# Rotated, normalised multi-head attention with bias and mask, then feed-forward

A Trainium2 kernel in raw Bass, and a series of changes to it. Each change is traced through the code, then its result is given.

The kernel rotates and normalises the input tokens, splits queries and keys into bf16 parts, and runs attention over four batches of 64 units, each unit holding one head and one tile of 128 query rows. For each unit the tensor engine computes scores into `bank_s`, the vector engine adds the bias from `ring` and takes the row maximum, the tensor engine turns the shifted scores, and the scalar engine applies the exponential. The sync engine streams the bias through the four slots of `ring`, and Pool adds the mask in place for three of every four heads, while the tensor engine adds it for head `ON_PE`. Slices of the next batch's projections and output projections of the previous batch share `bank_m` at fixed units of the loop. Counting semaphores order all engines, and a feed-forward stage follows the last batch.

## The inputs

The reference program's inputs, by name, type and shape:

~~~text
x: float32 [4, 512, 256]
condB_theta: float32 [4]
condB_phi: float32 [4]
itok_B_34_63: int32 [4]
fside_Bx16xSxS_0: float32 [4, 16, 512, 512]
mask_Bx1xSxS_bk0: bool [4, 1, 512, 512]
L1_cond_W_ada: float32 [256, 512]
L1_cond_b_ada: float32 [512]
L1_cond_Wq: float32 [256, 256]
L1_cond_bq: float32 [256]
L1_cond_Wk: float32 [256, 256]
L1_cond_bk: float32 [256]
L1_cond_Wv: float32 [256, 256]
L1_cond_bv: float32 [256]
L1_cond_Wo: float32 [256, 256]
L1_cond_bo: float32 [256]
L1_cond_W1: float32 [256, 1024]
L1_cond_b1: float32 [1024]
L1_cond_W2: float32 [1024, 256]
L1_cond_b2: float32 [256]
L1_cond_g2: float32 [256]
L1_cond_beta2: float32 [256]
~~~

## The kernel

This version passes the check below. Parts that the changes do not touch are left out, as marked.

~~~python
from contextlib import ExitStack
import math
import numpy as np
import concourse.bass as bass
from concourse import mybir
F32 = mybir.dt.float32
BF16 = mybir.dt.bfloat16
I32 = mybir.dt.int32
U8 = mybir.dt.uint8
U32 = mybir.dt.uint32
ALU = mybir.AluOpType
ACT = mybir.ActivationFunctionType
B, S, D, H, DH, F = 4, 512, 256, 16, 16, 1024
P = 128
NT = S // P
TILES = B * NT
NC = D // P
NF = F // P
QUADS = H // 4
HALF = 2 * P
HALVES = 2 * QUADS
UNITS = 8 * HALVES
LOADS = UNITS // 4
RING = 4
NSB = 4
NSC = 8
LEAD = 3
VW = 32
ONE = DH
EPS = 1e-5
MASKED = -1e30
LOWEST = -3.0e38
INV_2PI = 1.0 / (2.0 * math.pi)
ROUND = 12582912.0
TWO_PI_A = 6.28125
TWO_PI_B = float(np.float32(np.round((2.0 * math.pi - TWO_PI_A) * 2**22) / 2**22))
TWO_PI_C = 2.0 * math.pi - TWO_PI_A - TWO_PI_B
PI_IN = 3.1415925
TERMS = [(0, 0), (0, 1), (1, 0), (1, 1), (0, 2), (2, 0)]
ROWS = len(TERMS) * DH
MOVES = 2
STORES = []
for term, (of_q, of_k) in enumerate(TERMS):
    STORES += [(of_q, term, 0, 4)] if of_q == of_k else [(of_q, term, 0, 2), (of_k, term, 2, 4)]
SIN_E, COS_E, COS_T, SIN_T, COS_P, SIN_P, ANGLES = 0, 4, 8, 12, 16, 20, 24
C_ID, C_FREQ, C_TURN, C_PHASE, C_ALL = 0, P, P + 1, P + 1 + 24, P + 1 + 48
SLICE_AT = [12, 23, 29, 35]
OUT_AT = [7, 18]
PV_AT, COPY_AT, CTX_TURN_AT, DENOM_AT, DIVIDE_AT = 6, 8, 11, 14, 14
V_COPY_AT = 9
QK_BIAS_AT, CAST_AT, SLICE_V_AT, V_BIAS_AT, RESIDUAL_AT = 4, 3, 4, 6, 5
STORE_AT, STACK_AT = 46, 53
ON_PE = 3
POOL_MASKS = 3 * HALVES
def constants():
    c = np.zeros((P, C_ALL), np.float32)
    c[:, C_ID:C_ID + P] = np.eye(P, dtype=np.float32)
    step = np.float32(-math.log(10000.0) / (P - 1))
    c[:, C_FREQ] = np.exp(np.arange(P, dtype=np.float32) * step)
    for at in (COS_E, COS_T, COS_P):
        c[:, C_TURN + at:C_TURN + at + 4] = 0.25
        c[:, C_PHASE + at:C_PHASE + at + 4] = math.pi / 2
    return c
def rotate_then_attend_then_feed_forward(nc, x, theta, phi, timestep, bias, mask, w_ada, b_ada, wq, bq, wk, bk,
                                         wv, bv, wo, bo, w1, b1, w2, b2, g2, beta2, const, out):
    ctx = ExitStack()
    with ctx:
        def sb(name, shape, dt=F32):
            return ctx.enter_context(nc.sbuf_tensor(name, shape, dt))
        def sem(name):
            return ctx.enter_context(nc.semaphore(name))
        term_rows = nc.dram_tensor("term_rows", (4, P, len(TERMS), S), BF16, kind="Internal").ap()
        bank_s = [ctx.enter_context(nc.psum_tensor(f"bank_s{i}", [P, S], F32)) for i in range(NSB)]
        bank_t = [ctx.enter_context(nc.psum_tensor(f"bank_t{i}", [P, S], F32)) for i in range(2)]
        bank_c = ctx.enter_context(nc.psum_tensor("bank_c", [P, S], F32))
        bank_m = ctx.enter_context(nc.psum_tensor("bank_m", [P, S], F32))
        pair = [bank_c, bank_m]
        bank_ctx = bank_c[:, 0:HALF]
        bank_ctx_t = bank_c[:, HALF:2 * HALF]
        ring = sb("ring", [P, RING, 2, 2, S])
        probs = sb("probs", [P, 2, 4, NT, HALF])
        scores = sb("scores", [P, NSC, S])
        stack_q = sb("stack_q", [ROWS, 2, 4, S], BF16)
        stack_k = sb("stack_k", [ROWS, 2, 4, S], BF16)
        parts = sb("parts", [P, 3, 4, S], BF16)
        qk_full = sb("qk_full", [P, 4, P])
        qk_rest = sb("qk_rest", [P, 4, P])
        x_now = sb("x_now", [P, 2, D])
        xT = sb("xT", [P, 2, NC, P])
        X = sb("X", [P, TILES, D])
        V = sb("V", [P, NT, H, VW])
# ... lines 92 to 100 left out
        w_o = sb("w_o", [P, NC, D])
        b_qk = sb("b_qk", [P, 4])
        bv_row = sb("bv_row", [P, D])
        bo_row = sb("bo_row", [P, D])
        b2_row = sb("b2_row", [P, D])
        b1_col = sb("b1_col", [P, NF])
        g2_col = sb("g2_col", [P, NC])
        beta2_col = sb("beta2_col", [P, NC])
        eps = sb("eps", [P, 1])
        pool_spare = sb("pool_spare", [P, RING])
        dve_spare = sb("dve_spare", [P, 2])
        t_int = sb("t_int", [P, B], I32)
        angle = sb("angle", [P, ANGLES])
        turns = sb("turns", [P, ANGLES])
        sincos = sb("sincos", [P, ANGLES])
        minus = sb("minus", [P, ANGLES])
        emb = sb("emb", [P, 8])
        stats = sb("stats", [P, TILES, 6])
        meanvar = sb("meanvar", [P, TILES, 2])
# ... lines 120 to 142 left out
        yb = flat[:, 2048:3072].rearrange("p (t d) -> p t d", t=NT)
        o_sb = flat[:, 4096:6144].rearrange("p (a t d) -> p a t d", a=2, t=NT)
        angles_in = sem("angles_in")
        x_in = [sem(f"x_in{b}") for b in range(B)]
        mask_in = sem("mask_in")
        ada_in = sem("ada_in")
        proj_in = sem("proj_in")
        rows_in = sem("rows_in")
        ffn_in = sem("ffn_in")
        bias_in = [sem(f"bias_in{i}") for i in range(RING)]
        stored = sem("stored")
        stacked = [sem(f"stacked{i}") for i in range(2)]
        out_in = [sem(f"out_in{i}") for i in range(2)]
        ready = sem("ready")
        angle_step = sem("angle_step")
        sin_done = sem("sin_done")
        silu_done = sem("silu_done")
        wide_done = sem("wide_done")
        emb_done = sem("emb_done")
# ... lines 162 to 209 left out
        o_done = sem("o_done")
        FREE_S, FREE_SC, FREE_T, FREE_P, FREE_C, FREE_R, FREE_G, FREE_1 = NSB, NSC, 2, 2, 1, 2, 4, 1
        def unit(u):
            blk, j, q = u // 8, u % 8 // 2, u % 2
            return blk, j, 2 * (blk % 2) + q
        def block_at(u, after):
            return (u - after) // 8 - 1 if (u - after) % 8 == 0 else None
        def left_over(after):
            return [of for of in range(HALVES) if 8 * (of + 1) + after >= UNITS]
        def by_act(u):
            return u % 4 == 3
        def ff_bank(f):
            return (bank_t + bank_s[2:4])[f % 4]
        block = ctx.enter_context(nc.Block())
        def await_all(eng, *pairs):
            pairs = [(s, n if isinstance(n, int) else eng.snap(n)) for s, n in pairs]
            for s, n in pairs:
                eng.wait_ge(s, n)
        def stack(eng, b, g, first=False):
            through = [] if first else [(qk_done, b * UNITS + 16 * (g - 1))]
            in_dram = [(stored, b * (16 * len(STORES)) + 16 * len(STORES))] if g == 0 else []
            await_all(eng, *through, *in_dram)
            r = 64 * (g % 2)
            for dst, m in ((stack_q, g // 2), (stack_k, 2 + g // 2)):
                eng.dma_start(dst[:, g % 2, :, :], term_rows[m, r:r + 64].rearrange("(h d) s n -> (d s) h n", h=4))\
                    .then_inc(stacked[g % 2], 16)
        def store_parts(eng, b):
            eng.wait_ge(rest2, NT * (b + 1))
            eng.wait_ge(cast2, NT * (b + 1))
            if not isinstance(b, int) or b > 0:
                for i in range(2):
                    eng.wait_ge(stacked[i], b * (2 * MOVES * 16))
            for part, term, lo, hi in STORES:
                eng.dma_start(term_rows[lo:hi, :, term, :].rearrange("m p n -> p m n"), parts[:, part, lo:hi, :]).then_inc(stored, 16)
        @block.sync
        def _(sp):
            sp.dma_start(cst[:, :], const).then_inc(angles_in, 16)
            for src, at in ((timestep, None), (theta, COS_T), (theta, SIN_T), (phi, COS_P), (phi, SIN_P)):
                dst = t_int[:, :] if at is None else angle[:, at:at + B]
                sp.dma_start(dst, src.rearrange("(o b) -> o b", o=1).broadcast_to([P, B])).then_inc(angles_in, 16)
            sp.dma_start(x_raw[:, 0:NT, :], x[0].rearrange("(t p) d -> p t d", p=P)).then_inc(x_in[0], 16)
            sp.dma_start(w_ada_sb, w_ada.rearrange("(c p) n -> p c n", p=P)).then_inc(ada_in, 16)
            sp.dma_start(b_ada_row, b_ada.rearrange("(o n) -> o n", o=1).broadcast_to([P, 2 * D])).then_inc(ada_in, 16)
            for w, at in ((wq, 0), (wk, D)):
                sp.dma_start(w_qk[:, :, at:at + D], w.rearrange("(c p) n -> p c n", p=P)).then_inc(proj_in, 16)
            sp.dma_start(w_v[:, :, :], wv.rearrange("(c p) n -> p c n", p=P)).then_inc(proj_in, 16)
            sp.dma_start(w_o[:, :, :], wo.rearrange("(c p) n -> p c n", p=P)).then_inc(proj_in, 16)
            for v, at in ((bq, 0), (bk, 2)):
                sp.dma_start(b_qk[:, at:at + 2], v).then_inc(proj_in, 16)
            sp.dma_start(mask_words.rearrange("p (t k) -> p t k", t=TILES), mask.rearrange("b o (t p) k -> p (b o t) k", p=P)).then_inc(mask_in, 16)
            for b in range(1, B):
                sp.dma_start(x_raw[:, NT * b:NT * b + NT, :], x[b].rearrange("(t p) d -> p t d", p=P)).then_inc(x_in[b], 16)
            for v, row in ((bv, bv_row), (bo, bo_row), (b2, b2_row)):
                sp.dma_start(row[:, :], v.rearrange("(o n) -> o n", o=1).broadcast_to([P, D])).then_inc(rows_in, 16)
            sp.dma_start(b1_col[:, :], b1).then_inc(rows_in, 16)
            sp.dma_start(g2_col[:, :], g2).then_inc(rows_in, 16)
            sp.dma_start(beta2_col[:, :], beta2).then_inc(rows_in, 16)
            def load_bias(b, c, first=False):
                if not first:
                    sp.wait_ge(summed, b * UNITS + 4 * (c - RING) + 4 + FREE_S)
                blk, h = c // 2, 4 * (c // 4) + 2 * (c % 2)
                q0 = HALF * (blk % 2)
                src = bias[b] if first else bias[bass.ds(b, 1)].rearrange("o h q k -> (o h) q k")
                for i in range(2):
                    sp.dma_start(ring[:, c % RING, i, :, :], src[h + i, q0:q0 + HALF, :].rearrange("(t p) k -> p t k", p=P))\
                        .then_inc(bias_in[c % RING], 16)
            for c in range(RING):
                load_bias(0, c, first=True)
            store_parts(sp, 0)
            stack(sp, 0, 0, first=True)
            stack(sp, 0, 1, first=True)
            def batch(b, last):
                for c in range(RING, LOADS + RING):
                    if c < LOADS:
                        load_bias(b, c)
                    elif not last:
                        load_bias(b + 1, c - LOADS)
                    if c == 6:
                        stack(sp, b, 2)
                    if c == 10:
                        stack(sp, b, 3)
                if not last:
                    stack(sp, b + 1, 1)
            with sp.Fori(0, B - 1) as b:
                batch(b, False)
            batch(B - 1, True)
            sp.wait_ge(summed, B * UNITS + FREE_S)
            sp.dma_start(w1_sb, w1.rearrange("(c p) f -> p c f", p=P)).then_inc(ffn_in, 16)
            sp.dma_start(w2_sb, w2.rearrange("(c p) d -> p c d", p=P)).then_inc(ffn_in, 16)
            for b in range(B):
                for t in range(NT):
                    sp.wait_ge(o_done, NT * b + t + 1 + FREE_1)
                    sp.dma_start(out[b, P * t:P * t + P, :], o_sb[:, b % 2, t, :]).then_inc(out_in[b % 2], 16)
            for i in range(2):
                sp.wait_ge(out_in[i], 16 * TILES // 2)
        @block.gpsimd
        def _(pool):
            pool.memset(eps[:, :], EPS).then_inc(ready, 1)
            pool.memset(V[:, :, :, :], 0.0).then_inc(ready, 1)
            pool.wait_ge(ready, 2)
            pool.memset(V[:, :, :, ONE:ONE + 1], 1.0).then_inc(ready, 1)
            pool.wait_ge(angles_in, 16 * 6)
            pool.tensor_copy(ident_half[:, :], ident).then_inc(ready, 1)
            def mask_bias(b, c, h):
                if h == 0:
                    pool.wait_ge(bias_in[c % RING], (b * (LOADS // RING) + c // RING + 1) * 32)
                    pool.tensor_tensor(pool_spare[:, c % RING:c % RING + 1], eps[:, :], eps[:, :], ALU.add)
                q = 2 * (c // 2 % 2)
                src = ring[:, c % RING, h, :, :]
                pool.tensor_tensor(src, src, mask_add[:, bass.ds(b * NT + q, 2), :], ALU.add).then_inc(masked, 1)
            def first_rest(s, t):
                pool.wait_ge(qk_out, s + 1)
                pool.wait_ge(cast1, s + 1)
                pool.wait_ge(cast2, s)
                pool.wait_ge(rest2, s)
                pool.tensor_tensor(qk_rest[:, :, :], qk_full[:, :, :], parts[:, 0, :, P * t:P * t + P], ALU.subtract)\
                    .then_inc(rest1, 1)
            def second_rest(s, t):
                pool.wait_ge(rest1, s + 1)
                pool.wait_ge(cast2, s + 1)
                pool.tensor_tensor(parts[:, 2, :, P * t:P * t + P], qk_rest[:, :, :], parts[:, 1, :, P * t:P * t + P],
                                   ALU.subtract).then_inc(rest2, 1)
            def mask_load(b, c):
                for h in range(2):
                    if 2 * (c % 2) + h != ON_PE:
                        mask_bias(b, c, h)
            pool.wait_ge(mask_done, 1)
            for c in range(2):
                mask_load(0, c)
            for t in range(NT):
                first_rest(t, t)
                second_rest(t, t)
            pool.wait_ge(mask_done, 2)
            def batch(b, last):
                for c in range(2, LOADS + 2):
                    if c < LOADS:
                        mask_load(b, c)
                    elif not last:
                        mask_load(b + 1, c - LOADS)
                    for t, at in enumerate(SLICE_AT):
                        if not last:
                            if c == at // 4 + 3:
                                first_rest((b + 1) * NT + t, t)
                            if c == at // 4 + 4:
                                second_rest((b + 1) * NT + t, t)
            with pool.Fori(0, B - 1) as b:
                batch(b, False)
            batch(B - 1, True)
            pool.wait_ge(rows_in, 16 * 6)
            with pool.Fori(0, B) as b:
                pool.wait_ge(y_done, B * 2 + FREE_1)
                pool.wait_ge(o_done, b * NT + FREE_1)
                pool.tensor_tensor(yb, X[:, bass.ds(b * NT, NT), :],
                                   b2_row[:, :].rearrange("p (o d) -> p o d", o=1).broadcast_to([P, NT, D]),
                                   ALU.add).then_inc(yb_done, 1)
        @block.scalar
        def _(act):
# ... lines 367 to 370 left out
            def cosines(b):
                act.wait_ge(x_in[b], 16)
                for pair, at in ((0, COS_T), (2, COS_P)):
                    src, dst = (v[:, NT * b:NT * b + NT, :].rearrange("p t (n e) -> p (t n) e", e=4)[:, :, pair:pair + 2]
                                for v in (x_raw, X))
                    act.activation(dst, src, ACT.Copy, scale=sincos[:, at + b:at + b + 1]).then_inc(cos_part, 1)
            def deviations(lo, hi):
                act.wait_ge(aggr_done, hi)
                act.activation(sd[:, lo:hi], meanvar[:, lo:hi, 1], ACT.Sqrt, bias=eps[:, 0:1]).then_inc(sd_done, 1)
            def masks(lo, hi):
                act.activation(mask_add[:, lo:hi, :], mask_raw[:, lo:hi, :], ACT.Copy, scale=MASKED).then_inc(mask_done, 1)
            cosines(0)
            act.wait_ge(ready, 1)
# ... lines 384 to 387 left out
            def copy_x(s, t):
                if not isinstance(s, int) or s > 1:
                    act.wait_ge(x_turned, s - 1)
                src = X[:, bass.ds(s, 1), :].rearrange("p o d -> p (o d)")
                act.activation(x_now[:, t % 2, :], src, ACT.Copy).then_inc(x_copied, 1)
            def copy_xT(s, t, bank):
                act.wait_ge(x_turned, s + 1)
                if not isinstance(s, int) or s > 1:
                    act.wait_ge(v_proj, s - 1)
                act.activation(xT[:, t % 2, :, :], bank[:, 0:NC * P].rearrange("p (c n) -> p c n", c=NC), ACT.Copy)\
                    .then_inc(xT_out, 1)
            def cast_first(s, t, b, first=False):
                act.wait_ge(qk_out, s + 1)
                if t == 0 and not first:
                    act.wait_ge(stored, b * (16 * len(STORES)))
                act.activation(parts[:, 0, :, P * t:P * t + P], qk_full[:, :, :], ACT.Copy).then_inc(cast1, 1)
            def cast_second(s, t):
                act.wait_ge(rest1, s + 1)
                act.activation(parts[:, 1, :, P * t:P * t + P], qk_rest[:, :, :], ACT.Copy).then_inc(cast2, 1)
            act.wait_ge(normed, NT)
            for t in range(2):
# ... lines 409 to 423 left out
            masks(NT, TILES)
            def shift_act(b, u):
                act.wait_ge(summed, b * UNITS + u + 1 + FREE_S)
                act.activation(scores[:, u % NSC, :], scores[:, u % NSC, :], ACT.Identity, scale=-1.0,
                               bias=row_max[:, u % NSC:u % NSC + 1]).then_inc(shifted_act, 1)
            def exp(b, u):
                blk, j, q = unit(u)
                if u % 8 == 0:
                    act.wait_ge(pv_done, b * HALVES + blk - 2 + 1 + FREE_P)
                act.wait_ge(turned, b * UNITS + u + 1 + FREE_SC)
                act.activation(probs[:, blk % 2, j, :, P * (q % 2):P * (q % 2) + P],
                               bank_t[u % 2][:, :].rearrange("p (k q) -> p k q", k=NT), ACT.Exp,
                               scale=-1.0 if by_act(u) else 1.0).then_inc(exped, 1)
            def copy_ctx(b, blk):
                act.wait_ge(pv_done, b * HALVES + blk + 1 + FREE_P)
                act.wait_ge(ctx_turned, b * HALVES + blk - 2 + 1 + FREE_R)
                act.activation(ctx_raw[:, blk % 2, :], bank_ctx, ACT.Copy).then_inc(ctx_out, 1)
            def copy_back(b, i):
                act.wait_ge(back_turned, b * 2 + i + 1 + FREE_1)
                act.wait_ge(wo_done, b * 2 + FREE_1)
                act.activation(ctxT[:, :, HALF * i:HALF * i + HALF],
                               bank_m[:, :].rearrange("p (c n) -> p c n", c=NC), ACT.Copy).then_inc(back_out, 1)
            def batch(b, first, last):
                for u in range(UNITS):
                    if u + 2 < UNITS and by_act(u + 2):
                        shift_act(b, u + 2)
                    exp(b, u)
                    of = block_at(u, COPY_AT)
                    if of is not None and of >= 0:
                        copy_ctx(b, of)
                    elif of is not None and not first:
                        copy_ctx(b - 1, HALVES + of)
                    if u == V_COPY_AT:
                        act.wait_ge(v_out, (b + 1) * NT)
                        act.wait_ge(ready, 3)
                        act.wait_ge(pv_done, b * HALVES + FREE_P)
                        act.activation(V[:, :, :, 0:DH], V_next[:, :, :, :], ACT.Copy).then_inc(v_moved, 1)
                    if not first and u in (OUT_AT[0], OUT_AT[1]):
                        copy_back(b - 1, OUT_AT.index(u))
                    if not last and u == STORE_AT:
                        store_parts(act, b + 1)
                    if not last and u == STACK_AT:
                        stack(act, b + 1, 0)
                    if not last:
                        for t, at in enumerate(SLICE_AT):
                            s = (b + 1) * NT + t
                            if u == at - 3:
                                if t == 0 and first:
                                    act.wait_ge(normed, TILES)
                                copy_x(s, t)
                            if u == at - 1:
                                copy_xT(s, t, bank_m)
                            if u == at + CAST_AT:
                                cast_first(s, t, b + 1)
                            if u == at + CAST_AT + 2:
                                cast_second(s, t)
            batch(0, True, False)
            with act.Fori(1, B - 1) as b:
                batch(b, False, False)
            batch(B - 1, False, True)
            for of in left_over(COPY_AT):
                copy_ctx(B - 1, of)
            copy_back(B - 1, 0)
            copy_back(B - 1, 1)
            act.wait_ge(aggr_done, 2 * TILES)
            act.activation(sd2[:, :], meanvar2[:, :, 1], ACT.Sqrt, bias=eps[:, 0:1]).then_inc(sd_done, 1)
            act.wait_ge(rows_in, 16 * 6)
            def copy_hT(b):
                for c in range(NC):
                    act.wait_ge(h_turned, b * NC + c + 1)
                    if c == 0:
                        act.wait_ge(ff1_done, b * NF)
                    act.activation(hT[:, c, :], bank_s[c][:, :], ACT.Identity, scale=g2_col[:, c:c + 1],
                                   bias=beta2_col[:, c:c + 1]).then_inc(hT_out, 1)
            def feed(b, last):
                for f in range(NF):
                    act.wait_ge(ff1_done, b * NF + f + 1)
                    if f == 0:
                        act.wait_ge(ff2_done, b * NT + FREE_1)
                    act.activation(gT[:, f, :], ff_bank(f)[:, :], ACT.Gelu_apprx_sigmoid, bias=b1_col[:, f:f + 1])\
                        .then_inc(gelu_done, 1)
                if not last:
                    copy_hT(b + 1)
# ... lines 507 to 511 left out
        def _(pe):
# ... lines 513 to 519 left out
            def slice_turn(s, t, bank, y_before):
                pe.wait_ge(x_copied, s + 1)
                if y_before is None:
                    if s > 1:
                        pe.wait_ge(v_out, s - 1)
                else:
                    pe.wait_ge(v_out, s)
                    outs = sum(at < SLICE_AT[t] for at in OUT_AT)
                    if isinstance(y_before, int):
# ... lines 529 to 533 left out
            def slice_qk(s, t, bank):
                pe.wait_ge(xT_out, s + 1)
                for m in range(4):
                    for c in range(NC):
                        mm = pe.matmul(bank[:, P * m:P * m + P], w_qk[:, c, P * m:P * m + P], xT[:, t % 2, c, :],
                                       start=(c == 0), stop=(c == NC - 1))
                mm.then_inc(qk_proj, 1)
            def slice_v(s, t, bank):
                pe.wait_ge(qk_out, s + 1)
                for c in range(NC):
                    mm = pe.matmul(bank[:, 0:D], xT[:, t % 2, c, :], w_v[:, c, :], start=(c == 0), stop=(c == NC - 1))
                mm.then_inc(v_proj, 1)
# ... lines 546 to 550 left out
            for t in range(NT):
# ... lines 552 to 554 left out
                if t + 2 < NT:
                    slice_turn(t + 2, t + 2, pair[t % 2], None)
            pe.wait_ge(v_out, NT)
            pe.wait_ge(ready, 4)
            def qk(b, u):
                blk, j, q = unit(u)
                g = blk // 2
                pe.wait_ge(summed, b * UNITS + u - NSB + 1 + FREE_S)
                if u % 16 == 0:
                    pe.wait_ge(stacked[g % 2], (b * 2 + g // 2 + 1) * (MOVES * 16))
                mm = pe.matmul(bank_s[u % NSB][:, :], stack_q[:, g % 2, j, P * q:P * q + P], stack_k[:, g % 2, j, :],
                               start=True, stop=(j != ON_PE))
                if j == ON_PE:
                    at = b * NT + q
                    mask = mask_add[:, at, :] if isinstance(b, int) else mask_add[:, bass.ds(at, 1), :].rearrange("p o k -> p (o k)")
                    mm = pe.matmul(bank_s[u % NSB][:, :], ident_half[:, :], mask, start=False, stop=True)
                mm.then_inc(qk_done, 1)
            def turn(b, u):
                if by_act(u):
                    pe.wait_ge(shifted_act, b * (UNITS // 4) + u // 4 + 1)
                else:
                    pe.wait_ge(shifted, b * (UNITS - UNITS // 4) + u + 1 - (u + 1) // 4)
                pe.wait_ge(exped, b * UNITS + u - 2 + 1 + FREE_T)
                for k in range(NT):
                    mm = pe.transpose(bank_t[u % 2][:, P * k:P * k + P], scores[:, u % NSC, P * k:P * k + P], ident)
                mm.then_inc(turned, 1)
            def pv(b, blk, k):
                if k == 0:
                    pe.wait_ge(exped, b * UNITS + 8 * blk + 8 + FREE_T)
                    pe.wait_ge(ctx_norm, b * HALVES + blk + FREE_1)
                    pe.wait_ge(v_moved, b + 1)
                for j in range(4):
                    mm = pe.matmul(bank_ctx[VW * j:VW * j + VW, :], V[:, k, 4 * (blk // 2) + j, :],
                                   probs[:, blk % 2, j, k, :], start=(k == 0), stop=(k == NT - 1))
                if k == NT - 1:
                    mm.then_inc(pv_done, 1)
            def ctx_turn(b, blk):
                pe.wait_ge(ctx_out, b * HALVES + blk + 1 + FREE_C)
                for q in range(2):
                    mm = pe.transpose(bank_ctx_t[:, P * q:P * q + P], ctx_raw[:, blk % 2, P * q:P * q + P], ident)
                mm.then_inc(ctx_turned, 1)
            def back_turn(b, i):
                pe.wait_ge(ctx_norm, (b + 1) * HALVES - 1 + i + FREE_1)
                if i == 1:
                    pe.wait_ge(y_done, b * 2 + 1 + FREE_1)
                if isinstance(b, int) and b >= B - 2:
                    pe.wait_ge(v_out, B * NT)
                else:
                    pe.wait_ge(v_out, (b + 2) * NT + sum(at < OUT_AT[i] for at in SLICE_AT))
                for c in range(NC):
                    for q in range(2):
                        mm = pe.transpose(bank_m[:, P * (2 * c + q):P * (2 * c + q) + P],
                                          ctx_tok[:, 2 * i + q, P * c:P * c + P], ident)
                mm.then_inc(back_turned, 1)
            def project_out(b, i):
                pe.wait_ge(back_out, b * 2 + i + 1)
                for q in range(2):
                    for c in range(NC):
                        at = P * (2 * i + q)
                        mm = pe.matmul(bank_m[:, D * q:D * q + D], ctxT[:, c, at:at + P], w_o[:, c, :],
                                       start=(c == 0), stop=(c == NC - 1))
                mm.then_inc(wo_done, 1)
            def batch(b, first, last):
                for u in range(UNITS):
                    blk, p = u // 8, u % 8
                    if u + LEAD < UNITS:
                        qk(b, u + LEAD)
                    elif not last:
                        qk(b + 1, u + LEAD - UNITS)
                    if u > 0:
                        turn(b, u - 1)
                    elif not first:
                        turn(b - 1, UNITS - 1)
                    of = block_at(u, CTX_TURN_AT)
                    if of is not None and of >= 0:
                        ctx_turn(b, of)
                    elif of is not None and not first:
                        ctx_turn(b - 1, HALVES + of)
                    for k in range(NT):
                        of = block_at(u, PV_AT + k)
                        if of is not None and of >= 0:
                            pv(b, of, k)
                        elif of is not None and not first:
                            pv(b - 1, HALVES + of, k)
                    for i, at in enumerate(OUT_AT):
                        if u == at and not first:
                            back_turn(b - 1, i)
                        if u == at + 2 and not first:
                            project_out(b - 1, i)
                    if not last:
                        for t, at in enumerate(SLICE_AT):
                            s = (b + 1) * NT + t
                            if u == at:
                                slice_turn(s, t, bank_m, b * 2)
                            if u == at + 1:
                                slice_qk(s, t, bank_m)
                            if u == at + SLICE_V_AT:
                                slice_v(s, t, bank_m)
# ... lines 653 to 669 left out
            def turn_h(b):
                for c in range(NC):
                    for t in range(NT):
                        if c == 0:
                            pe.wait_ge(h_done, b * NT + t + 1)
                        if t == 0:
                            pe.wait_ge(hT_out, b * NC)
                        mm = pe.transpose(bank_s[c][:, P * t:P * t + P], h_now[:, t, P * c:P * c + P], ident)
                    mm.then_inc(h_turned, 1)
            def feed(b, last):
                pe.wait_ge(hT_out, (b + 1) * NC)
                for f in range(NF):
# ... lines 682 to 705 left out
        def _(dve):
# ... lines 707 to 711 left out
            def step(ins):
                steps[0] += 1
                ins.then_inc(angle_step, 1)
                dve.wait_ge(angle_step, steps[0])
# ... lines 716 to 723 left out
            for part in (TWO_PI_A, TWO_PI_B, TWO_PI_C):
# ... lines 725 to 729 left out
                else:
                    ins.then_inc(minus_done, 1)
                    dve.wait_ge(minus_done, 1)
            dve.tensor_tensor(angle[:, :], angle[:, :], cst[:, C_PHASE:C_PHASE + ANGLES], ALU.add).then_inc(minus_done, 1)
            dve.wait_ge(minus_done, 2)
            step(dve.tensor_scalar(angle[:, :], angle[:, :], -PI_IN, None, ALU.max))
# ... lines 736 to 741 left out
            def sines(b):
                for i, (to, fro, s) in enumerate(((0, 1, sincos[:, SIN_T + b:SIN_T + b + 1]), (1, 0, minus[:, SIN_T + b:SIN_T + b + 1]),
                                                  (2, 3, sincos[:, SIN_P + b:SIN_P + b + 1]), (3, 2, minus[:, SIN_P + b:SIN_P + b + 1]))):
                    if i % 2 == 0:
                        dve.wait_ge(cos_part, 2 * b + i // 2 + 1)
                    src, dst = (v[:, NT * b:NT * b + NT, :].rearrange("p t (n e) -> p (t n) e", e=4) for v in (x_raw, X))
                    dve.scalar_tensor_tensor(out=dst[:, :, to], in0=src[:, :, fro], scalar=s, in1=dst[:, :, to],
                                             op0=ALU.mult, op1=ALU.add).then_inc(rotated, 1)
            def statistics(b):
                dve.wait_ge(rotated, 4 * b + 4)
                for i in range(NT * b, NT * b + NT):
                    dve.bn_stats(stats[:, i, :], X[:, i, :]).then_inc(stat_done, 1)
                for i in range(NT * b, NT * b + NT):
                    dve.wait_ge(stat_done, i + 1)
                    dve.bn_aggr(meanvar[:, i, :], stats[:, i, :]).then_inc(aggr_done, 1)
            sines(0)
            statistics(0)
            for b in range(B):
# ... lines 760 to 763 left out
                dve.scalar_tensor_tensor(out=row_scale[:, b, 0:D], in0=src[:, 0:D], scalar=1.0, in1=b_ada_row[:, 0:D],
                                         op0=ALU.add, op1=ALU.add).then_inc(row_done, 1)
                dve.tensor_tensor(row_scale[:, b, D:2 * D], src[:, D:2 * D], b_ada_row[:, D:2 * D], ALU.add).then_inc(row_done, 1)
            def reciprocals(lo, hi, n):
                dve.wait_ge(sd_done, n)
                dve.reciprocal(rstd[:, lo:hi], sd[:, lo:hi]).then_inc(rstd_done, 1)
                dve.wait_ge(rstd_done, n)
            reciprocals(0, NT, 1)
            dve.wait_ge(row_done, 2 * B)
            def norm_batch(b):
                for t in range(NT):
                    i = NT * b + t
                    dve.scalar_tensor_tensor(out=X[:, i, :], in0=X[:, i, :], scalar=meanvar[:, i, 0:1],
                                             in1=row_scale[:, b, 0:D], op0=ALU.subtract, op1=ALU.mult).then_inc(centred, 1)
                for t in range(NT):
                    i = NT * b + t
                    dve.wait_ge(centred, i + 1)
                    dve.scalar_tensor_tensor(out=X[:, i, :], in0=X[:, i, :], scalar=rstd[:, i:i + 1],
                                             in1=row_scale[:, b, D:2 * D], op0=ALU.mult, op1=ALU.add).then_inc(normed, 1)
            def qk_bias(s, bank):
                dve.wait_ge(qk_proj, s + 1)
                dve.wait_ge(rest1, s)
                dve.wait_ge(cast1, s)
                dve.tensor_tensor(qk_full[:, :, :], bank[:, :].rearrange("p (m n) -> p m n", m=4),
                                  b_qk[:, :].rearrange("p (m o) -> p m o", o=1).broadcast_to([P, 4, P]), ALU.add)\
                    .then_inc(qk_out, 1)
            def v_bias(s, t, b, bank):
                dve.wait_ge(v_proj, s + 1)
                if t == 0:
                    dve.wait_ge(v_moved, b)
                dve.tensor_tensor(V_next[:, t, :, :], bank[:, 0:D].rearrange("p (h w) -> p h w", h=H),
                                  bv_row[:, :].rearrange("p (h w) -> p h w", h=H), ALU.add).then_inc(v_out, 1)
            norm_batch(0)
            dve.wait_ge(wscaled, 2)
# ... lines 798 to 806 left out
                statistics(b)
            reciprocals(NT, TILES, 2)
            for b in range(1, B):
                norm_batch(b)
            def await_sum(b, u):
                dve.wait_ge(qk_done, b * UNITS + u + 1)
                blk, j, q = unit(u)
                if j != ON_PE:
                    dve.wait_ge(masked, b * POOL_MASKS + 3 * blk + j + 1)
                dve.wait_ge(turned, b * UNITS + u - NSC + 1 + FREE_SC)
            def sum_max(b, u):
                c = u // 4
                dve.tensor_tensor_reduce(out=scores[:, u % NSC, :], in0=bank_s[u % NSB][:, :],
                                         in1=ring[:, c % RING, u % 4 // 2, u % 2, :], scale=1.0, scalar=LOWEST,
                                         op0=ALU.add, op1=ALU.max, accum_out=row_max[:, u % NSC:u % NSC + 1]).then_inc(summed, 1)
            def shift(b, u, last=False):
                if not by_act(u):
                    dve.wait_ge(summed, b * UNITS + u + 1 + FREE_S)
                if u + 2 < UNITS:
                    await_sum(b, u + 2)
                elif not last:
                    await_sum(b + 1, u + 2 - UNITS)
                if by_act(u):
                    dve.tensor_copy(dve_spare[:, 0:1], eps[:, :])
                else:
                    dve.tensor_scalar(scores[:, u % NSC, :], scores[:, u % NSC, :], row_max[:, u % NSC:u % NSC + 1], None,
                                      ALU.subtract).then_inc(shifted, 1)
            def denominator(b, blk):
                dve.wait_ge(ctx_turned, b * HALVES + blk + 1 + FREE_R)
                dve.reciprocal(ctx_sum[:, :, :], bank_ctx_t.rearrange("p (q h w) -> p q h w", q=2, h=4)[:, :, :, ONE])\
                    .then_inc(ctx_recip, 1)
# ... lines 838 to 848 left out
            def residual(b, i):
                src = bank_m[:, :].rearrange("p (q d) -> p q d", q=2)
                dst = X[:, bass.ds(b * NT + 2 * i, 2), :]
                dve.wait_ge(wo_done, b * 2 + i + 1 + FREE_1)
                dve.tensor_tensor(dst, src, dst, ALU.add).then_inc(wo_bias, 1)
                dve.wait_ge(wo_bias, b * 2 + i + 1)
                dve.tensor_tensor(dst, dst, bo_row[:, :].rearrange("p (o d) -> p o d", o=1).broadcast_to([P, 2, D]), ALU.add)\
                    .then_inc(y_done, 1)
            def residual_stats(b, i):
                dve.wait_ge(y_done, b * 2 + i + 1 + FREE_1)
                for q in range(2):
                    at = b * NT + 2 * i + q
                    dve.bn_stats(stats2[:, bass.ds(at, 1), :].rearrange("p o s -> p (o s)"),
                                 X[:, bass.ds(at, 1), :].rearrange("p o s -> p (o s)")).then_inc(stat_done, 1)
            def batch(b, first, last):
                for u in range(UNITS):
                    blk, p = u // 8, u % 8
                    if first and u < 2:
                        await_sum(b, u)
                    sum_max(b, u)
                    if u > 0:
                        shift(b, u - 1, last)
                    elif not first:
                        shift(b - 1, UNITS - 1)
                    for what, at in ((denominator, DENOM_AT), (divide, DIVIDE_AT)):
                        of = block_at(u, at)
                        if of is not None and of >= 0:
                            what(b, of)
                        elif of is not None and not first:
                            what(b - 1, HALVES + of)
                    for i, at in enumerate(OUT_AT):
                        if u == at + RESIDUAL_AT and not first:
                            residual(b - 1, i)
                        if u == at + RESIDUAL_AT + 1 and not first:
                            residual_stats(b - 1, i)
                    if not last:
                        for t, at in enumerate(SLICE_AT):
                            s = (b + 1) * NT + t
                            if u == at + QK_BIAS_AT:
                                qk_bias(s, bank_m)
                            if u == at + V_BIAS_AT:
                                v_bias(s, t, b + 1, bank_m)
# ... lines 891 to 908 left out
            def normalise(b):
                dve.wait_ge(h_turned, b * NC)
                for t in range(NT):
                    at = b * NT + t
                    dve.tensor_scalar(h_now[:, t, :], X[:, bass.ds(at, 1), :].rearrange("p o d -> p (o d)"),
                                      meanvar2[:, bass.ds(at, 1), 0], rstd2[:, bass.ds(at, 1)],
                                      ALU.subtract, ALU.mult).then_inc(h_done, 1)
            def finish(b):
                dve.wait_ge(yb_done, b + 1)
                for t in range(NT):
                    dve.wait_ge(ff2_done, b * NT + t + 1 + FREE_1)
                    dve.tensor_tensor(o_sb[:, b % 2, t, :], pair[t % 2][:, 0:D], yb[:, t, :], ALU.add).then_inc(o_done, 1)
            normalise(0)
            for b in range(B):
# ... lines 923 to 927 left out
_INS = ["x", "condB_theta", "condB_phi", "itok_B_34_63", "fside_Bx16xSxS_0", "mask_Bx1xSxS_bk0",
# ... lines 929 to 931 left out
_COLUMNS = ["bq", "bk", "b1", "g2", "beta2"]
def kernel(**inputs):
# ... lines 934 to 937 left out
    for name in _INS + ["constants"]:
# ... lines 939 to 944 left out
        args.append(nc.dram_tensor(f"in_{name}", a.shape, mybir.dt.from_np(a.dtype), kind="ExternalInput").ap())
    out = nc.dram_tensor("out", (B, S, D), F32, kind="ExternalOutput").ap()
# ... lines 947 to 950 left out
~~~

## The check

Each version is built for the chip and then run in the instruction-level simulator with its race detector on. The run must end, and the outputs must be finite and agree with the reference within bounds. A version can fail by a data race (a PSUM bank conflict among them), a semaphore race, a deadlock, NaN or inf, wrong values, a read of memory that it has not written, or a refusal by the build. The simulator fills memory that was never written with NaN and refuses most reads of bytes that still belong to an earlier tile.

## Change 1, to the kernel above

~~~diff
--- before.py
+++ after.py
@@ -49,7 +49,7 @@
 PV_AT, COPY_AT, CTX_TURN_AT, DENOM_AT, DIVIDE_AT = 6, 8, 11, 14, 14
 V_COPY_AT = 9
 QK_BIAS_AT, CAST_AT, SLICE_V_AT, V_BIAS_AT, RESIDUAL_AT = 4, 3, 4, 6, 5
-STORE_AT, STACK_AT = 46, 53
+STORE_AT, STACK_AT = [46, 49], 54
 ON_PE = 3
 POOL_MASKS = 3 * HALVES
 def constants():
@@ -107,7 +107,7 @@
         g2_col = sb("g2_col", [P, NC])
         beta2_col = sb("beta2_col", [P, NC])
         eps = sb("eps", [P, 1])
-        pool_spare = sb("pool_spare", [P, RING])
+        pool_spare = sb("pool_spare", [P, 2 * RING])
         dve_spare = sb("dve_spare", [P, 2])
         t_int = sb("t_int", [P, B], I32)
         angle = sb("angle", [P, ANGLES])
@@ -149,7 +149,7 @@
         proj_in = sem("proj_in")
         rows_in = sem("rows_in")
         ffn_in = sem("ffn_in")
-        bias_in = [sem(f"bias_in{i}") for i in range(RING)]
+        bias_in = [[sem(f"bias_in{i}_{h}") for h in range(2)] for i in range(RING)]
         stored = sem("stored")
         stacked = [sem(f"stacked{i}") for i in range(2)]
         out_in = [sem(f"out_in{i}") for i in range(2)]
@@ -233,13 +233,14 @@
             for dst, m in ((stack_q, g // 2), (stack_k, 2 + g // 2)):
                 eng.dma_start(dst[:, g % 2, :, :], term_rows[m, r:r + 64].rearrange("(h d) s n -> (d s) h n", h=4))\
                     .then_inc(stacked[g % 2], 16)
-        def store_parts(eng, b):
-            eng.wait_ge(rest2, NT * (b + 1))
-            eng.wait_ge(cast2, NT * (b + 1))
-            if not isinstance(b, int) or b > 0:
-                for i in range(2):
-                    eng.wait_ge(stacked[i], b * (2 * MOVES * 16))
-            for part, term, lo, hi in STORES:
+        def store_parts(eng, b, i):
+            if i == 0:
+                eng.wait_ge(rest2, NT * (b + 1))
+                eng.wait_ge(cast2, NT * (b + 1))
+                if not isinstance(b, int) or b > 0:
+                    for j in range(2):
+                        eng.wait_ge(stacked[j], b * (2 * MOVES * 16))
+            for part, term, lo, hi in STORES[5 * i:5 * i + 5]:
                 eng.dma_start(term_rows[lo:hi, :, term, :].rearrange("m p n -> p m n"), parts[:, part, lo:hi, :]).then_inc(stored, 16)
         @block.sync
         def _(sp):
@@ -271,11 +272,14 @@
                 q0 = HALF * (blk % 2)
                 src = bias[b] if first else bias[bass.ds(b, 1)].rearrange("o h q k -> (o h) q k")
                 for i in range(2):
+                    if not first:
+                        sp.wait_ge(summed, b * UNITS + 4 * (c - RING) + 2 * i + 2 + FREE_S)
                     sp.dma_start(ring[:, c % RING, i, :, :], src[h + i, q0:q0 + HALF, :].rearrange("(t p) k -> p t k", p=P))\
-                        .then_inc(bias_in[c % RING], 16)
+                        .then_inc(bias_in[c % RING][i], 16)
             for c in range(RING):
                 load_bias(0, c, first=True)
-            store_parts(sp, 0)
+            store_parts(sp, 0, 0)
+            store_parts(sp, 0, 1)
             stack(sp, 0, 0, first=True)
             stack(sp, 0, 1, first=True)
             def batch(b, last):
@@ -311,9 +315,8 @@
             pool.wait_ge(angles_in, 16 * 6)
             pool.tensor_copy(ident_half[:, :], ident).then_inc(ready, 1)
             def mask_bias(b, c, h):
-                if h == 0:
-                    pool.wait_ge(bias_in[c % RING], (b * (LOADS // RING) + c // RING + 1) * 32)
-                    pool.tensor_tensor(pool_spare[:, c % RING:c % RING + 1], eps[:, :], eps[:, :], ALU.add)
+                pool.wait_ge(bias_in[c % RING][h], (b * (LOADS // RING) + c // RING + 1) * 16)
+                pool.tensor_tensor(pool_spare[:, 2 * (c % RING) + h:2 * (c % RING) + h + 1], eps[:, :], eps[:, :], ALU.add)
                 q = 2 * (c // 2 % 2)
                 src = ring[:, c % RING, h, :, :]
                 pool.tensor_tensor(src, src, mask_add[:, bass.ds(b * NT + q, 2), :], ALU.add).then_inc(masked, 1)
@@ -460,8 +463,8 @@
                         act.activation(V[:, :, :, 0:DH], V_next[:, :, :, :], ACT.Copy).then_inc(v_moved, 1)
                     if not first and u in (OUT_AT[0], OUT_AT[1]):
                         copy_back(b - 1, OUT_AT.index(u))
-                    if not last and u == STORE_AT:
-                        store_parts(act, b + 1)
+                    if not last and u in STORE_AT:
+                        store_parts(act, b + 1, STORE_AT.index(u))
                     if not last and u == STACK_AT:
                         stack(act, b + 1, 0)
                     if not last:
@@ -813,6 +816,9 @@
                 blk, j, q = unit(u)
                 if j != ON_PE:
                     dve.wait_ge(masked, b * POOL_MASKS + 3 * blk + j + 1)
+                elif q % 2 == 0:
+                    c = u // 4
+                    dve.wait_ge(bias_in[c % RING][1], (b * (LOADS // RING) + c // RING + 1) * 16)
                 dve.wait_ge(turned, b * UNITS + u - NSC + 1 + FREE_SC)
             def sum_max(b, u):
                 c = u // 4
~~~

The change gives each half of a `ring` slot its own `bias_in` semaphore, with matching waits for the loads, Pool and the vector engine, and splits `store_parts` into two calls. Two things are to be checked: whether every `sum_max` read of a half that Pool does not mask follows that half's load, and whether the two `store_parts` calls issue all of `STORES` after `rest2`, `cast2` and `stacked` are met.

Units `4c` to `4c + 3` read slot `c % RING`, the first two from half 0 and the last two from half 1. `mask_load` skips head `ON_PE` = 3, so the halves without a Pool add are half 1 of odd `c`, read by units with `u % 8` of 6 and 7. For 6, `j` is 3 and `q % 2` is 0, and `await_sum` waits on `bias_in[c % RING][1]` for `(b * 4 + c // 4 + 1) * 16`. Each slot is loaded four times a batch and each half adds 16 per load, so that count means this load in full. The `sum_max` of 7 follows on the same in-order queue.

`STORES` has two terms of one entry and four of two, ten in all, so `STORES[5 * i:5 * i + 5]` covers 0 to 4 and 5 to 9. Call 0 holds the waits on `rest2`, `cast2` and `stacked`. Call 1 stands later on the same issuing engine: back to back on sync, units 46 and 49 on scalar. `stored` gains 160 per batch, which `stack` at unit 54 awaits.

Verdict: it passes the check.

Result: the version passed the check.

## Change 2, on top of change 1

~~~diff
--- before.py
+++ after.py
@@ -266,8 +266,6 @@
             sp.dma_start(g2_col[:, :], g2).then_inc(rows_in, 16)
             sp.dma_start(beta2_col[:, :], beta2).then_inc(rows_in, 16)
             def load_bias(b, c, first=False):
-                if not first:
-                    sp.wait_ge(summed, b * UNITS + 4 * (c - RING) + 4 + FREE_S)
                 blk, h = c // 2, 4 * (c // 4) + 2 * (c % 2)
                 q0 = HALF * (blk % 2)
                 src = bias[b] if first else bias[bass.ds(b, 1)].rearrange("o h q k -> (o h) q k")
~~~

The change removes from `load_bias` the wait on `summed` for the whole `ring` slot and leaves the wait before each half's load. Two things are to be checked: whether the count `4 * (c - RING) + 2 * i + 2 + FREE_S` is reached only after both `sum_max` reads of half `i`, and whether Pool's in-place add and the earlier load of that half are finished by then.

Half `i` of the slot holds load `c - RING`, and units `4 * (c - RING) + 2 * i` and the next one read it. The vector engine raises `summed` once per unit in order, and `shift` waits for `u + 1 + FREE_S` after unit `u`, so `FREE_S` is an offset of 4. For `c` = 4 the waits are 6 for half 0, after units 0 and 1, and 8 for half 1, after units 0 to 3. Half 1 may still be read while half 0 is reloaded, but index `i` of `ring` keeps their bytes apart.

For heads 0 to 2, `await_sum` waits for `masked` of `b * POOL_MASKS + 3 * blk + j + 1`, which Pool raises when its add ends, and Pool first waited on that half's own `bias_in`. For head 3 there is no add, and `await_sum` waits on `bias_in[c % RING][1]` itself. Both come before the `sum_max` that raises `summed`, so the earlier load and the add are over when the new load is issued. Each `bias_in` therefore counts one transfer at a time.

Verdict: it passes the check.

Result: the version passed the check.

## Change 3, to the kernel above

~~~diff
--- before.py
+++ after.py
@@ -44,12 +44,11 @@
     STORES += [(of_q, term, 0, 4)] if of_q == of_k else [(of_q, term, 0, 2), (of_k, term, 2, 4)]
 SIN_E, COS_E, COS_T, SIN_T, COS_P, SIN_P, ANGLES = 0, 4, 8, 12, 16, 20, 24
 C_ID, C_FREQ, C_TURN, C_PHASE, C_ALL = 0, P, P + 1, P + 1 + 24, P + 1 + 48
-SLICE_AT = [12, 23, 29, 35]
-OUT_AT = [7, 18]
+SLICE_AT = [12, 24, 31, 38]
+OUT_AT = [7, 19]
 PV_AT, COPY_AT, CTX_TURN_AT, DENOM_AT, DIVIDE_AT = 6, 8, 11, 14, 14
 V_COPY_AT = 9
-QK_BIAS_AT, CAST_AT, SLICE_V_AT, V_BIAS_AT, RESIDUAL_AT = 4, 3, 4, 6, 5
-STORE_AT, STACK_AT = 46, 53
+QK_BIAS_AT, CAST_AT, SLICE_V_AT, V_BIAS_AT, RESIDUAL_AT = 4, 3, 4, 7, 5
 ON_PE = 3
 POOL_MASKS = 3 * HALVES
 def constants():
@@ -273,11 +272,31 @@
                 for i in range(2):
                     sp.dma_start(ring[:, c % RING, i, :, :], src[h + i, q0:q0 + HALF, :].rearrange("(t p) k -> p t k", p=P))\
                         .then_inc(bias_in[c % RING], 16)
+            def await_all(*pairs):
+                pairs = [(s, n if isinstance(n, int) else sp.snap(n)) for s, n in pairs]
+                for s, n in pairs:
+                    sp.wait_ge(s, n)
+            def store_parts(b, some):
+                split = NT * (b + 1)
+                if 0 in some:
+                    before = [] if isinstance(b, int) and b == 0 else [(stacked[i], b * (2 * MOVES * 16)) for i in range(2)]
+                    await_all((rest2, split), (cast2, split), *before)
+                for i in some:
+                    part, term, lo, hi = STORES[i]
+                    sp.dma_start(term_rows[lo:hi, :, term, :].rearrange("m p n -> p m n"), parts[:, part, lo:hi, :]).then_inc(stored, 16)
+            def stack(b, g, first=False):
+                through = [] if first else [(qk_done, b * UNITS + 16 * (g - 1))]
+                in_dram = [(stored, b * (16 * len(STORES)) + 16 * len(STORES))] if g == 0 else []
+                await_all(*through, *in_dram)
+                r = 64 * (g % 2)
+                for dst, m in ((stack_q, g // 2), (stack_k, 2 + g // 2)):
+                    sp.dma_start(dst[:, g % 2, :, :], term_rows[m, r:r + 64].rearrange("(h d) s n -> (d s) h n", h=4))\
+                        .then_inc(stacked[g % 2], 16)
             for c in range(RING):
                 load_bias(0, c, first=True)
-            store_parts(sp, 0)
-            stack(sp, 0, 0, first=True)
-            stack(sp, 0, 1, first=True)
+            store_parts(0, range(len(STORES)))
+            stack(0, 0, first=True)
+            stack(0, 1, first=True)
             def batch(b, last):
                 for c in range(RING, LOADS + RING):
                     if c < LOADS:
@@ -285,11 +304,18 @@
                     elif not last:
                         load_bias(b + 1, c - LOADS)
                     if c == 6:
-                        stack(sp, b, 2)
+                        stack(b, 2)
                     if c == 10:
-                        stack(sp, b, 3)
+                        stack(b, 3)
+                    if not last:
+                        if c == 14:
+                            store_parts(b + 1, range(0, 5))
+                        if c == 15:
+                            store_parts(b + 1, range(5, len(STORES)))
+                        if c == 16:
+                            stack(b + 1, 0)
                 if not last:
-                    stack(sp, b + 1, 1)
+                    stack(b + 1, 1)
             with sp.Fori(0, B - 1) as b:
                 batch(b, False)
             batch(B - 1, True)
@@ -460,10 +486,6 @@
                         act.activation(V[:, :, :, 0:DH], V_next[:, :, :, :], ACT.Copy).then_inc(v_moved, 1)
                     if not first and u in (OUT_AT[0], OUT_AT[1]):
                         copy_back(b - 1, OUT_AT.index(u))
-                    if not last and u == STORE_AT:
-                        store_parts(act, b + 1)
-                    if not last and u == STACK_AT:
-                        stack(act, b + 1, 0)
                     if not last:
                         for t, at in enumerate(SLICE_AT):
                             s = (b + 1) * NT + t
~~~

The change moves the later batches' `store_parts` and `stack` calls from the scalar queue to the sync queue, among the bias loads, and shifts `SLICE_AT`, `OUT_AT` and `V_BIAS_AT`. Two things are to be checked: whether each wait on the sync queue can be met without a `load_bias` queued behind it, and whether `bank_m` passes between slices and output projections only after its last reader.

At `c == 14` loads up to 14 are queued when `store_parts(b + 1, range(0, 5))` waits for `4 * (b + 2)` on `rest2` and `cast2`. The last slice begins at unit 38: `qk_bias` is at 42, the scalar casts at 41 and 43, and Pool's subtractions at its `c` of 12 and 13, behind `mask_load` of those. Unit 43 reads load 10, so load 13 is the last one needed. The `stacked` counts are completed by the calls at `c` of 6 and 10. `stack(b + 1, 0)` needs 48 units of `qk_done` and the stores queued ahead of it; `stack(b + 1, 1)` needs all 64, and the last `qk` waits for the sum of unit 59, in load 14. Nothing waits for a load behind it.

On `bank_m` projections start at 7 and 19, slices at 12, 24, 31 and 38. `back_turn` still adds 0 and 1, and `outs` is 1, 2, 2, 2, which fits that order. `slice_turn` waits for the previous slice's `v_out`; the second `back_turn` waits for slice 0's `v_out` and the first residual's `y_done`. `v_bias` at `at + 7` needs `slice_v` of `at + 4` and, for slice 0 at unit 19, the `v_moved` of scalar unit 9.

Verdict: it passes the check.

Result: the version passed the check.

## Change 4, on top of change 3

This one passes the check and is taken as given; later changes start from it.

~~~diff
--- before.py
+++ after.py
@@ -220,26 +220,6 @@
         def ff_bank(f):
             return (bank_t + bank_s[2:4])[f % 4]
         block = ctx.enter_context(nc.Block())
-        def await_all(eng, *pairs):
-            pairs = [(s, n if isinstance(n, int) else eng.snap(n)) for s, n in pairs]
-            for s, n in pairs:
-                eng.wait_ge(s, n)
-        def stack(eng, b, g, first=False):
-            through = [] if first else [(qk_done, b * UNITS + 16 * (g - 1))]
-            in_dram = [(stored, b * (16 * len(STORES)) + 16 * len(STORES))] if g == 0 else []
-            await_all(eng, *through, *in_dram)
-            r = 64 * (g % 2)
-            for dst, m in ((stack_q, g // 2), (stack_k, 2 + g // 2)):
-                eng.dma_start(dst[:, g % 2, :, :], term_rows[m, r:r + 64].rearrange("(h d) s n -> (d s) h n", h=4))\
-                    .then_inc(stacked[g % 2], 16)
-        def store_parts(eng, b):
-            eng.wait_ge(rest2, NT * (b + 1))
-            eng.wait_ge(cast2, NT * (b + 1))
-            if not isinstance(b, int) or b > 0:
-                for i in range(2):
-                    eng.wait_ge(stacked[i], b * (2 * MOVES * 16))
-            for part, term, lo, hi in STORES:
-                eng.dma_start(term_rows[lo:hi, :, term, :].rearrange("m p n -> p m n"), parts[:, part, lo:hi, :]).then_inc(stored, 16)
         @block.sync
         def _(sp):
             sp.dma_start(cst[:, :], const).then_inc(angles_in, 16)
~~~

## Change 5, on top of change 4

~~~diff
--- before.py
+++ after.py
@@ -44,10 +44,11 @@
     STORES += [(of_q, term, 0, 4)] if of_q == of_k else [(of_q, term, 0, 2), (of_k, term, 2, 4)]
 SIN_E, COS_E, COS_T, SIN_T, COS_P, SIN_P, ANGLES = 0, 4, 8, 12, 16, 20, 24
 C_ID, C_FREQ, C_TURN, C_PHASE, C_ALL = 0, P, P + 1, P + 1 + 24, P + 1 + 48
-SLICE_AT = [12, 24, 31, 38]
-OUT_AT = [7, 19]
+SLICE_AT = [3, 22, 29, 36]
+OUT_AT = [11, 16]
 PV_AT, COPY_AT, CTX_TURN_AT, DENOM_AT, DIVIDE_AT = 6, 8, 11, 14, 14
 V_COPY_AT = 9
+SLICES_FIRST = sum(at < OUT_AT[0] for at in SLICE_AT)
 QK_BIAS_AT, CAST_AT, SLICE_V_AT, V_BIAS_AT, RESIDUAL_AT = 4, 3, 4, 7, 5
 ON_PE = 3
 POOL_MASKS = 3 * HALVES
@@ -216,7 +217,7 @@
         def left_over(after):
             return [of for of in range(HALVES) if 8 * (of + 1) + after >= UNITS]
         def by_act(u):
-            return u % 4 == 3
+            return u % 4 == 2
         def ff_bank(f):
             return (bank_t + bank_s[2:4])[f % 4]
         block = ctx.enter_context(nc.Block())
@@ -288,11 +289,11 @@
                     if c == 10:
                         stack(b, 3)
                     if not last:
-                        if c == 14:
+                        if c == 15:
                             store_parts(b + 1, range(0, 5))
-                        if c == 15:
+                        if c == 16:
                             store_parts(b + 1, range(5, len(STORES)))
-                        if c == 16:
+                        if c == 17:
                             stack(b + 1, 0)
                 if not last:
                     stack(b + 1, 1)
@@ -451,8 +452,8 @@
                                bank_m[:, :].rearrange("p (c n) -> p c n", c=NC), ACT.Copy).then_inc(back_out, 1)
             def batch(b, first, last):
                 for u in range(UNITS):
-                    if u + 2 < UNITS and by_act(u + 2):
-                        shift_act(b, u + 2)
+                    if u + 1 < UNITS and by_act(u + 1):
+                        shift_act(b, u + 1)
                     exp(b, u)
                     of = block_at(u, COPY_AT)
                     if of is not None and of >= 0:
@@ -599,10 +600,10 @@
                 pe.wait_ge(ctx_norm, (b + 1) * HALVES - 1 + i + FREE_1)
                 if i == 1:
                     pe.wait_ge(y_done, b * 2 + 1 + FREE_1)
-                if isinstance(b, int) and b >= B - 2:
+                elif isinstance(b, int) and b == B - 1:
                     pe.wait_ge(v_out, B * NT)
                 else:
-                    pe.wait_ge(v_out, (b + 2) * NT + sum(at < OUT_AT[i] for at in SLICE_AT))
+                    pe.wait_ge(v_out, (b + 2) * NT + (0 if isinstance(b, int) and b == B - 2 else SLICES_FIRST))
                 for c in range(NC):
                     for q in range(2):
                         mm = pe.transpose(bank_m[:, P * (2 * c + q):P * (2 * c + q) + P],
~~~

The change moves slices, output projections and stores to other units, makes `by_act` choose `u % 4 == 2` with `shift_act` one unit ahead, and rewrites the waits of `back_turn`. Two things are to be checked: whether the scalar engine reaches the copy that raises `v_moved` without a `summed` count that lies behind `v_bias`, and whether `back_turn` overwrites `bank_m` only after its last reader.

With `u % 4 == 2` and `shift_act(b, u + 1)`, the last shift before the copy at `V_COPY_AT` = 9 is that of unit 10, at the head of scalar unit 9. Within the batch it waits for `10 + 1 + FREE_S` on `summed`, the eleventh sum, which `sum_max` of unit 10 supplies. In vector unit 10, `sum_max` and `shift(b, u - 1, last)` come first, and slice 0's `v_bias`, at 3 + 7 = 10, comes after them. `exp` of unit 9 needs the turn of unit 9, which needs that `shift` and the `exp` of unit 7, and nothing behind `v_bias`. The copy's own waits count work of the start-up or of the previous batch, so `v_moved` rises without `v_bias`.

`back_turn` with `i == 0`, at unit 11, follows slice 0 on `bank_m`. `SLICES_FIRST` is 1, since only 3 lies below 11. In batch 1 the `v_out` count is 9: eight slices of batches 0 and 1, and slice 0 of batch 2. In the last batch no slice runs and the count is 16. With `i == 1`, at unit 16, no slice lies between, and the last reader is `residual(b, 0)`. It raises `y_done` only behind its `wo_bias` wait, so its read of `bank_m` has ended.

Verdict: it passes the check.

Result: the version passed the check.

## Change 6, on top of change 4

~~~diff
--- before.py
+++ after.py
@@ -44,10 +44,11 @@
     STORES += [(of_q, term, 0, 4)] if of_q == of_k else [(of_q, term, 0, 2), (of_k, term, 2, 4)]
 SIN_E, COS_E, COS_T, SIN_T, COS_P, SIN_P, ANGLES = 0, 4, 8, 12, 16, 20, 24
 C_ID, C_FREQ, C_TURN, C_PHASE, C_ALL = 0, P, P + 1, P + 1 + 24, P + 1 + 48
-SLICE_AT = [12, 24, 31, 38]
-OUT_AT = [7, 19]
+SLICE_AT = [3, 22, 29, 36]
+OUT_AT = [11, 16]
 PV_AT, COPY_AT, CTX_TURN_AT, DENOM_AT, DIVIDE_AT = 6, 8, 11, 14, 14
 V_COPY_AT = 9
+SLICES_FIRST = sum(at < OUT_AT[0] for at in SLICE_AT)
 QK_BIAS_AT, CAST_AT, SLICE_V_AT, V_BIAS_AT, RESIDUAL_AT = 4, 3, 4, 7, 5
 ON_PE = 3
 POOL_MASKS = 3 * HALVES
~~~

The change sets `SLICE_AT` to `[3, 22, 29, 36]` and `OUT_AT` to `[11, 16]`, and adds the constant `SLICES_FIRST`. Two things are to be checked: whether the `v_out` and `y_done` counts in `back_turn` and `slice_turn` match the new order on `bank_m`, and whether the scalar engine reaches the copy that raises `v_moved` without a `summed` count that lies behind `v_bias`.

`slice_turn` computes `outs = sum(at < SLICE_AT[t] for at in OUT_AT)`, now 0 for slice 0 and 2 for the other three. `back_turn` adds `sum(at < OUT_AT[i] for at in SLICE_AT)`, now 1 for both values of `i`, and for `i == 1` also waits for the first residual through `y_done`. These counts follow the new order: slice 0, both projections, slices 1 to 3.

Slice 0's `v_bias` now falls in vector unit 3 + 7 = 10, behind `sum_max` of unit 10 and before that of unit 11. With `t == 0` it waits for `v_moved` to reach `b + 1`, which is 1 in batch 0. The scalar engine raises `v_moved` in unit `V_COPY_AT` = 9. That unit begins with `shift_act(b, u + 2)`, since `by_act(11)` is true, and this waits for `11 + 1 + FREE_S` on `summed`, the twelfth sum. Only eleven sums have run. The twelfth is queued behind `v_bias`, `v_bias` waits for the copy, and the copy is queued behind the wait for the twelfth. Neither engine moves again.

Verdict: it deadlocks.

Result: the version deadlocked.

~~~text
DeadlockException: Deadlock detected!
simulate(): machine quiescent with 15 timeline(s) still parked — deadlock:
  Core 0: ACT waits for DVE, DVE waits for ACT.
  The program has branches, so an instruction said to be still to come may never run.
  Core 0: ACT is stuck at I-801 (Activation, kernel.py:434): summed (Sem151) is 15 and must be >= 16. DVE I-6773 (ISA, kernel.py:822) would add 1, but 
~~~
